# A change to a kernel

A Trainium2 kernel in Tile. Each change is traced through the code before it is run; then its result is given, and at the end why.

## The inputs

The reference program's inputs, by name, type and shape:

~~~text
x: float32 [16, 384, 16, 16]
L0_conv_qk_w: float32 [768, 384]
L0_conv_alpha: float32 [1, 12, 1, 1]
L0_conv_beta: float32 [1, 12, 1, 1]
L0_conv_gamma: float32 [1, 12, 1, 1]
L1_conv_dw_w: float32 [384, 1, 7, 7]
L1_conv_dw_b: float32 [384]
L1_conv_ln_g: float32 [384]
L1_conv_ln_b: float32 [384]
L1_conv_w1: float32 [384, 1536]
L1_conv_b1: float32 [1536]
L1_conv_grn_g: float32 [1536]
L1_conv_grn_b: float32 [1536]
L1_conv_w2: float32 [1536, 384]
L1_conv_b2: float32 [384]
L2_conv_fusion_w: float32 [384, 768]
L2_conv_fusion_b: float32 [384]
L2_conv_ln_w: float32 [384]
L2_conv_ln_b: float32 [384]
L3_conv_bn1_w: float32 [384]
L3_conv_bn1_b: float32 [384]
L3_conv_bn1_m: float32 [384]
L3_conv_bn1_v: float32 [384]
L3_conv_cw1: float32 [384, 384]
L3_conv_cb1: float32 [384]
L3_conv_dw: float32 [384, 1, 3, 3]
L3_conv_db: float32 [384]
L3_conv_bn2_w: float32 [384]
L3_conv_bn2_b: float32 [384]
L3_conv_bn2_m: float32 [384]
L3_conv_bn2_v: float32 [384]
L3_conv_cw2: float32 [384, 384]
L3_conv_cb2: float32 [384]
L3_conv_qkv_w: float32 [1152, 384]
L3_conv_proj_w: float32 [384, 384]
L3_conv_proj_b: float32 [384]
L3_conv_ln_w: float32 [384]
L3_conv_ln_b: float32 [384]
L3_conv_mlp_w1: float32 [384, 1536]
L3_conv_mlp_b1: float32 [1536]
L3_conv_mlp_w2: float32 [1536, 384]
L3_conv_mlp_b2: float32 [384]
~~~

## The kernel

This version passes the check below. Parts that the changes do not touch are left out, as marked.

~~~python
from contextlib import ExitStack
import concourse.bass as bass
import concourse.tile as tile
from concourse import mybir
from concourse.bass import ts
from concourse.masks import make_identity
from concourse._compat import with_exitstack
F32 = mybir.dt.float32
AF = mybir.ActivationFunctionType
ALU = mybir.AluOpType
AX = mybir.AxisListType
PSUM = bass.MemoryType.PSUM
DRAM = bass.MemoryType.DRAM
P = 128
C = 384
NC = C // P
NB = 2
NF = 8
HW = 16
S = HW * HW
N = NF * S
HD = 32
NPAIR = C // (2 * HD)
FF = 4 * C
NFC = FF // P
BLK = 512
NBLK = N // BLK
NIP = NBLK
NQC = N // P
PAIRED = (NB * NC - 1) * NBLK + 1
LEAD = (18 * NQC + 6, 20 * NQC + 6)
FIRST = NQC + 10
TURNS = (
# ... lines 34 to 42 left out
AFTER = ('hid', 0, 2, 1)
RANK = {
# ... lines 45 to 49 left out
SLACK = 0.142
JUNK = 2
ADDS = (4,) * 24
XB, YB, SB = 12, 2, 22
TB = BLK // P
RB = 2 * HW
HD3 = 48
MOST = 1e18
NJ = 4
PJ = 2 * HD3
NZ = PJ + 2 * NJ
MK = PJ + NJ * 2 * NJ
_VECS = [
# ... lines 63 to 70 left out
_WIDE = ["L1_b1", "L1_grn_g", "L1_grn_b", "L3_mlp_b1"]
_COL, _NCOL = {}, 0
# ... lines 73 to 79 left out
    def __init__(self, tc, engine):
        self.tc, self.engine, self.last = tc, engine, None
    def __getattr__(self, name):
        make = getattr(self.engine, name)
        def pinned(*args, **kw):
            self.last = self.tc.keep_in_program_order(make(*args, **kw))
            return self.last
        return pinned
LAG = {"PE": 0.2, "ACT": 0.14, "DVE": 0.12}
class Op:
    def __init__(self, engine, length, after=(), takes=(), gives=(), makes=None, lag=None, table=None):
        self.engine, self.length, self.after = engine, length, after
        self.lag = LAG.get(engine, 0.0) if lag is None else lag
        self.takes, self.gives, self.makes, self.table = takes, gives, makes, table
        self.ready = None
class Plan:
    def __init__(self, room):
        self.room = {tag: [0.0] * n for tag, n in room.items()}
        self.free_at = {e: 0.0 for e in ("PE", "ACT", "DVE", "SP")}
        self.made, self.table = {}, None
    def start(self, op):
        at = self.free_at.get(op.engine, 0.0)
        for a in op.after:
            a = a if isinstance(a, Op) else self.made.get(a)
            if a is None or a.ready is None:
                return None
# ... lines 106 to 114 left out
    def run(self, op):
        at = self.start(op)
# ... lines 117 to 121 left out
        if op.engine:
            self.free_at[op.engine] = at + op.length
        op.ready = at + op.length + op.lag
        for tag, n in op.gives:
            self.room[tag] = sorted(self.room[tag] + [op.ready] * n)
        if op.makes:
            self.made[op.makes] = op
        self.table = op.table or self.table
    def level(self, later):
        at = max(self.free_at.values())
        self.free_at = {e: at + later.get(e, 0.0) for e in self.free_at}
    def mark(self, key):
        self.made[key] = Op(None, 0.0, lag=0.0)
        self.made[key].ready = 0.0
    def step(self, task):
        if task.head is None or self.start(task.head) is None:
            return False
        self.run(task.head)
        task.advance()
        return True
    def holds(self, task, tag):
        return task.head is not None and not any(t == tag for t, _ in task.head.takes)
    def all(self, tasks, slack):
        while True:
            starts = []
            for t in tasks:
                at = None if t.head is None else self.start(t.head)
                if at is not None:
                    starts.append((at, t.rank, t))
            if not starts:
                assert all(t.head is None for t in tasks), [t.name for t in tasks if t.head]
                return
            first = min(starts, key=lambda s: s[:2])[0] + slack
            self.step(min((s for s in starts if s[0] <= first), key=lambda s: (s[1], s[0]))[2])
# ... lines 156 to 175 left out
def ahead(t):
    worst = gain = 0.0
    while (t + 1) % NQC:
        t += 1
        pe, dve = pace(t)
        gain += pe - dve
        worst = min(worst, gain)
    return worst
class Task:
    def __init__(self, name, rank, ops):
        self.name, self.rank, self.ops, self.rest = name, rank, ops, 0
        self.head = next(ops, None)
    def advance(self):
        self.head = next(self.ops, None)
def channel_means(dve, pool, X, cols, b, act=None):
    parts = pool.tile([P, NC, NBLK], F32, tag="parts", name=f"parts_{b}")
    gm = pool.tile([P, NC], F32, tag="gm", name=f"gm_{b}")
    def part(n):
        dve.tensor_reduce(parts[:, :, n], X[b][n], AX.X, ALU.add)
    def chunk(n, c):
        junk = pool.tile([P, BLK], F32, tag="junk", name=f"mean_{b}_{n}_{c}", bufs=1)
        act.activation(
            junk, X[b][n][:, c, :], AF.Identity, accum_out=parts[:, c, n : n + 1]
        )
    def whole():
        dve.tensor_reduce(gm, parts, AX.X, ALU.add)
        dve.scalar_tensor_tensor(gm, gm, -1.0 / N, cols("gamma"), ALU.mult, ALU.mult)
# ... lines 203 to 207 left out
def attention_general(tc, X, L0, block, col, cols, ident, first_loads):
    nc = tc.nc
    with ExitStack() as actx:
        wqp = actx.enter_context(tc.tile_pool(name="wqp", bufs=1))
        wqk_sb = wqp.tile([P, NC, 2, NC, P], F32, name="wqk_sb")
        first_loads(wqk_sb)
        vp = actx.enter_context(tc.tile_pool(name="vp", bufs=NQC))
        qkp = actx.enter_context(tc.tile_pool(name="qkp", bufs=2))
        ep = actx.enter_context(tc.tile_pool(name="ep", bufs=2))
        np_ = actx.enter_context(tc.tile_pool(name="np", bufs=4))
        sp = actx.enter_context(tc.tile_pool(name="sp", bufs=2))
        ps1 = actx.enter_context(tc.tile_pool(name="ps1", bufs=2, space=PSUM))
        ps2 = actx.enter_context(tc.tile_pool(name="ps2", bufs=2, space=PSUM))
        psa = actx.enter_context(tc.tile_pool(name="psa", bufs=2, space=PSUM))
        def bank(name):
            return ps1.tile([P, BLK], F32, tag="bank", name=name)
        for b in range(NB):
            V = []
            for t in range(NQC):
# ... lines 227 to 231 left out
                v = vp.tile([P, NPAIR, 3, HD], F32, tag="v", name=f"v_{b}_{t}")
# ... lines 233 to 243 left out
            for pr in range(NPAIR):
                g, half = pr // 2, pr % 2
                q = qkp.tile([P, N], F32, tag="q", name=f"q_{b}_{pr}")
                k = qkp.tile([P, N], F32, tag="k", name=f"k_{b}_{pr}")
# ... lines 248 to 271 left out
                mx = sp.tile([P, 2 * NQC, NBLK], F32, tag="mx", name=f"mx_{b}_{pr}")
# ... lines 273 to 283 left out
                nm = sp.tile([P, 2 * NQC], F32, tag="nm", name=f"nm_{b}_{pr}")
# ... lines 285 to 287 left out
                nmT = sp.tile([2 * NQC, P], F32, tag="nmT", name=f"nmT_{b}_{pr}")
                nc.vector.tensor_copy(nmT, nmp[: 2 * NQC, :P])
                for j in range(2):
                    nc.sync.dma_start(
                        q[64 * j + HD : 64 * j + HD + 1, :].rearrange(
                            "o (t p) -> o t p", p=P
# ... lines 294 to 296 left out
                for n in range(NBLK):
                    av = psa.tile([P, BLK], F32, tag="av", name=f"av_{b}_{pr}_{n}")
                    for t in range(NQC):
                        st = ps2.tile([P, 2, BLK], F32, tag="st", name=f"st_{b}_{pr}_{n}_{t}")
# ... lines 301 to 309 left out
                        e = ep.tile([P, 2, BLK], F32, tag="e", name=f"e_{b}_{pr}_{n}_{t}")
# ... lines 311 to 319 left out
                    if half == 0:
                        va[n] = np_.tile([P, BLK], F32, tag="va", name=f"va_{b}_{g}_{n}")
                        dn[n] = np_.tile([P, BLK], F32, tag="dn", name=f"dn_{b}_{g}_{n}")
# ... lines 323 to 326 left out
                    if half == 1:
                        xg = np_.tile([P, BLK], F32, tag="xg", name=f"xg_{b}_{g}_{n}", bufs=1)
# ... lines 329 to 334 left out
                        )
                        nc.vector.reciprocal(dn[n], dn[n])
                        nc.vector.tensor_tensor(va[n], va[n], dn[n], ALU.mult)
                        nc.vector.scalar_tensor_tensor(
                            L0[b][n][:, g, :], va[n], col("beta", g), xg, ALU.mult, ALU.add
                        )
def attention(tc, X, xt, L0, block, small, col, cols, ones, load_qk, banks, fill, bound):
# ... lines 342 to 344 left out
    with ExitStack() as actx:
        pool = lambda name, bufs, **kw: actx.enter_context(tc.tile_pool(name=name, bufs=bufs, **kw))
        wqk_sb = pool("wqp", 1).tile([P, NC, 2, NC, P], F32, name="wqk_sb")
# ... lines 348 to 350 left out
        op = pool("op", 2)
        pb = pool("pb", 8, space=PSUM, reuse_waits="tile")
        dp = pool("dp", 2, space=DRAM)
        def bank(name):
            return pb.tile([P, BLK], F32, tag="bank", name=name)
        banks.append(bank)
        fill(-1)
        def projections(b, g):
            made = {w: [None] * NBLK for w in "qkv"}
            u = b * NC + g
            def qk(j, n, pp):
                w = "qk"[j]
                for c in range(NC):
                    pe.matmul(
                        pp,
                        wqk_sb[:, g, j, c, :],
                        X[b][n][:, c, :],
                        start=(c == 0),
                        stop=(c == NC - 1),
                    )
                o = made[w][n] = small(f"{w}_{u}_{n}")
                return lambda: act.copy(o, pp)
            def values(n):
                o = made["v"][n] = small(f"v_{u}_{n}")
                nc.sync.dma_start(o, xt[b, g, n])
            def key(n, pp):
                values(n)
                return qk(1, n, pp)
# ... lines 379 to 383 left out
        def unit(u, made, gm):
# ... lines 385 to 388 left out
            def scores(n, t):
                es = ep.tile([P, 4, BLK], F32, tag="e", name=f"e_{u}_{n}_{t}")
# ... lines 391 to 403 left out
            def weighted(n, t, es):
# ... lines 405 to 417 left out
                elif at == 1:
                    summed = sp.tile([P, 4, BLK], F32, tag="s", name=f"s_{u}_{n}_{t}")
# ... lines 420 to 440 left out
                if end:
                    va = op.tile([P, BLK], F32, tag="va", name=f"va_{u}_{n}")
                    act.activation(va, acc["av"], AF.Copy, scale=1.0)
                    xg = op.tile([P, BLK], F32, tag="xg", name=f"xg_{u}_{n}")
# ... lines 445 to 450 left out
            def weights(n, t, summed, at):
                if t == adds[n] - 1 and at.start == 0:
                    acc["dn"] = bank(f"dn_{u}_{n}")
                for h in range(4):
                    pe.matmul(
                        acc["dn"][HD * h : HD * (h + 1), at],
                        ones[:, :HD],
                        summed[:, h, at],
                        start=(t == adds[n] - 1 and at.start == 0),
                        stop=(t == NQC - 1),
                    )
            def finish(n, va, xg):
# ... lines 463 to 465 left out
                sums = op.tile([P, BLK], F32, tag="sums", name=f"sums_{u}_{n}", bufs=1)
                act.activation(sums, acc["dn"], AF.Identity, accum_out=bound[:, 0, k : k + 1])
                away = dp.tile([4, BLK], F32, tag="away", name=f"away_{u}_{n}")
                nc.sync.dma_start(away, sums[0:P:HD, :])
                few = op.tile([P, BLK // HD], F32, tag="few", name=f"few_{u}_{n}")
                nc.sync.dma_start(few, away.rearrange("h (j k) -> (h j) k", j=HD))
                r = op.tile([P, BLK], F32, tag="r", name=f"r_{u}_{n}", bufs=1)
                def invert():
                    dve.reciprocal(few, few)
                    back = dp.tile([P, BLK // HD], F32, tag="back", name=f"back_{u}_{n}")
                    nc.sync.dma_start(back, few)
                    for h in range(4):
                        nc.sync.dma_start(
                            r[ts(h, HD)],
                            back[ts(h, HD)]
                            .rearrange("j k -> (j k)")
                            .unsqueeze(0)
                            .to_broadcast([HD, BLK]),
                        )
                def scale():
                    dve.tensor_tensor(va, va, r, ALU.mult)
                def put():
                    dve.scalar_tensor_tensor(
                        L0[b][n][:, g, :], va, col("beta", g), xg, ALU.mult, ALU.add
                    )
                def check():
                    junk = op.tile([P, BLK // HD], F32, tag="bit", name=f"bit_{u}_{n}", bufs=1)
                    act.activation(junk, few, AF.Identity, accum_out=bound[:, 1, k : k + 1])
                first = (k + 1) * NQC + (0 if k < PAIRED else 2)
                for i, f in ((2, invert), (4, check), (6, scale), (7, put)):
# ... lines 496 to 501 left out
        def project(name, steps):
            for copy in [f(bank(f"{name}_{i}")) for i, f in enumerate(steps)]:
                copy()
            return 2.7 * len(steps)
# ... lines 506 to 508 left out
        before = None
# ... lines 510 to 557 left out
):
    nc = tc.nc
    fast = unsafe is not None
    const = ctx.enter_context(tc.tile_pool(name="const", bufs=1))
    blocks = ctx.enter_context(tc.tile_pool(name="blocks", bufs=XB))
    def block(name, tag="x"):
        return blocks.tile([P, NC, BLK], F32, tag=tag, name=name, bufs=XB if tag == "x" else YB)
    X = {b: [block(f"x_{b}_{n}") for n in range(NBLK)] for b in range(NB)}
    vec = const.tile([P, _NCOL], F32, name="vec")
    mk = const.tile([P, MK + C], F32, name="mk")
    def load_x(b, n):
        nc.sync.dma_start(X[b][n], x[b, n])
    def load_qk(t, groups=range(NC)):
        for g in groups:
            nc.sync.dma_start(t[:, g], wqk[g])
    def first_loads(t):
        load_qk(t, [0])
        for n in range(NBLK):
            load_x(0, n)
        load_qk(t, range(1, NC))
        nc.sync.dma_start(mk, masks)
        for n in range(NBLK):
            load_x(1, n)
    nc.scalar.dma_start(vec, vecs)
    ident = const.tile([P, P], F32, name="ident")
    make_identity(nc, ident)
    ones = const.tile([P, P], F32, name="ones")
    nc.vector.memset(ones, 1.0)
    def col(name, c, k=0):
        at, n = _COL[name]
        return vec[:, at + c * n + k : at + c * n + k + 1]
    def cols(name, n=NC):
        at, _ = _COL[name]
        return vec[:, at : at + n]
    def constant(value, name):
        t = const.tile([P, 1], F32, name=name)
        nc.vector.memset(t, value)
        return t
    eps6, eps5 = constant(1e-6, "eps6"), constant(1e-5, "eps5")
    minus1, half1 = constant(-1.0, "minus1"), constant(0.5, "half1")
    bn = []
    for k, bias in (("L3_bn1_", None), ("L3_bn2_", "L3_db")):
        sc = const.tile([P, NC], F32, name=f"sc_{k}")
        sh = const.tile([P, NC], F32, name=f"sh_{k}")
        nc.scalar.activation(sc, cols(k + "v"), AF.Sqrt, bias=eps5)
        nc.vector.reciprocal(sc, sc)
        nc.vector.tensor_tensor(sc, sc, cols(k + "w"), ALU.mult)
        if bias is None:
            nc.vector.tensor_scalar(sh, cols(k + "m"), -1.0, None, ALU.mult)
        else:
            nc.vector.tensor_tensor(sh, cols(bias), cols(k + "m"), ALU.subtract)
        nc.vector.tensor_tensor(sh, sh, sc, ALU.mult)
        nc.vector.tensor_tensor(sh, sh, cols(k + "b"), ALU.add)
        bn.append((sc, sh))
    (sc1, sh1), (sc2, sh2) = bn
    dw3 = const.tile([P, NC, 9], F32, name="dw3")
    nc.vector.tensor_tensor(
        dw3,
        cols("L3_dw", 9 * NC).rearrange("p (c k) -> p c k", k=9),
        sc2.unsqueeze(2).to_broadcast([P, NC, 9]),
        ALU.mult,
    )
    fb = const.tile([P, NC], F32, name="fb")
    cb1 = const.tile([P, NC], F32, name="cb1")
    bound = const.tile([P, 2, NB * NC * NBLK], F32, name="bound")
    pe, act, dve = (InOrder(tc, e) for e in (nc.tensor, nc.scalar, nc.vector))
    banks = []
    pools = {}
    def open_pool(name, bufs, **kw):
        pools[name] = ctx.enter_context(tc.tile_pool(name=name, bufs=bufs, **kw))
    def small(name):
        return pools["s"].tile([P, BLK], F32, tag="s", name=name)
    def mm(name):
        return banks[-1](name)
    def load(pool, name, src, shape, pn=P):
        t = pools[pool].tile([P, *shape], F32, tag=pool, name=name)
        nc.sync.dma_start(t[:pn], src.rearrange("(k p) o -> p k o", p=pn))
        return t
    def vector(n, **kw):
        return Op("DVE", 0.07 + 0.00104 * n, **kw)
    def fused(n, **kw):
        return Op("DVE", 0.13 + 0.00104 * n, **kw)
    def scalar(n, columns=0, **kw):
        return Op("ACT", 0.04 + 0.00086 * n + 0.1 * columns, **kw)
    def tensor(n, **kw):
        return Op("PE", 0.00168 * n, **kw)
    plan = Plan({"s": SB, "mm": 8, "x": XB - 2 * NBLK, "y": YB, "wa": NC, "wb": NC})
    L0 = {b: [None] * NBLK for b in range(NB)}
    Y, W = {}, {}
    FG = FF // NC
    NG = FG // P
    def weights(pool, w, k, first):
        yield Op("SP", 2.5, takes=[(pool, 1)], makes=(pool, first, k), lag=0.0 if pool == "wa" and first + k == 0 else 3.0)
        W[pool, first, k] = (
            load(pool, f"{pool}_{first}_{k}", w[:, ts(k, FG)], (NC, FG))
            if pool == "wa"
            else load(pool, f"{pool}_{first}_{k}", w[ts(k, FG), :], (NG, C))
        )
    def middle_weights():
        W["fw"] = []
        for k in range(2):
            yield Op("SP", 2.0, makes=("fw", k), lag=3.0)
            W["fw"].append(load("wm", f"fw_{k}", fusion_wT[ts(k, C), :], (NC, C)))
        for name, src in (("ca", cw1T), ("cb", cw2T)):
            yield Op("SP", 2.0, makes=name, lag=3.0)
            W[name] = load("wm", name, src, (NC, C))
        W["qkv"] = []
        for k in range(3):
            yield Op("SP", 2.0, makes=("qkv", k), lag=3.0)
            W["qkv"].append(load("wm", f"qkv_{k}", qkv_wT[:, ts(k, C)], (NC, C)))
        yield Op("SP", 2.0, makes="pw", lag=3.0)
        W["pw"] = load("wp", "pw", proj_wT, (NC, C))
    def fusion_bias():
        yield tensor(NC, takes=[("mm", 1)])
        pm = mm("pm")
        pe.matmul(pm[:, :NC], ones, cols("L2_fusion_b"), start=True, stop=True)
        fm = pools["tiny"].tile([P, 1], F32, tag="fm1", name="fm1")
        yield vector(NC, gives=[("mm", 1)])
        dve.tensor_reduce(fm, pm[:, :NC], AX.X, ALU.add)
        yield vector(NC)
        dve.scalar_tensor_tensor(
            fb, fm.to_broadcast([P, NC]), -1.0 / C, cols("L2_fusion_b"), ALU.mult, ALU.add
        )
    def prepare():
        for k in range(2):
            fw = pools["tiny"].tile([P, NC], F32, tag="fm", name=f"fm_{k}")
            yield vector(NC * C, after=[("fw", k)])
            dve.tensor_reduce(fw, W["fw"][k], AX.X, ALU.add)
            yield vector(NC)
            dve.tensor_scalar(fw, fw, 1.0 / C, None, ALU.mult)
            yield vector(NC * C, makes=("fw ready", k))
            dve.tensor_tensor(
                W["fw"][k], W["fw"][k], fw.unsqueeze(2).to_broadcast([P, NC, C]), ALU.subtract
            )
        yield tensor(9 * 200, after=["ca"], takes=[("mm", 1)])
        pb = mm("pb1")
        for c in range(NC):
            for k in range(NC):
                pe.matmul(
                    pb[:, c : c + 1],
                    W["ca"][:, k, ts(c, P)],
                    sh1[:, k : k + 1],
                    start=(k == 0),
                    stop=(k == NC - 1),
                )
        yield vector(NC, gives=[("mm", 1)])
        dve.tensor_tensor(cb1, pb[:, :NC], cols("L3_cb1"), ALU.add)
        yield vector(NC * C, makes="ca ready")
        dve.tensor_tensor(
            W["ca"], W["ca"], sc1.unsqueeze(2).to_broadcast([P, NC, C]), ALU.mult
        )
    def safety():
        yield vector(2 * NB * NC * NBLK, after=[("hid", 0, 1, 0)])
        top = pools["tiny"].tile([P, 1], F32, tag="top", name="top")
        dve.tensor_reduce(top, bound, AX.XY, ALU.max)
        yield tensor(P, takes=[("mm", 1)])
        pt = mm("pt")
        pe.transpose(pt[:1, :P], top, ident)
        yield vector(P, gives=[("mm", 1)])
        flag = pools["tiny"].tile([1, 1], F32, tag="flag", name="flag")
# ... lines 718 to 722 left out
    def depthwise(y, src, weight, bias, taps, last, **kw):
# ... lines 724 to 728 left out
        for dy in range(-r, r + 1):
            h0, h1 = max(0, -dy), HW - max(0, dy)
            for dx in range(-r, r + 1):
# ... lines 732 to 735 left out
                end = dy == r and dx == r
                prev = fused((h1 - h0) * (c1 - c0), after=[prev], makes=last if end else None)
                yield prev
                dve.scalar_tensor_tensor(
# ... lines 740 to 746 left out
    def together(*parts):
        parts = [[next(p), p] for p in parts]
        while parts:
            for p in list(parts):
                yield p[0]
                p[0] = next(p[1], None)
                if p[0] is None:
                    parts.remove(p)
    def convolutions():
        todo = [[(0, 0, 0)], [(0, 1, 0)], [(0, 0, 1)], [(0, 0, 2)], [(0, 1, 1), (0, 1, 2)]]
        todo += [[(b, i, c) for c in range(NC)] for b in range(NB) for i in range(NBLK)][YB:]
        for chunks in todo:
            for b, i, c in chunks:
                if c == 0:
                    tag = "y" if b == 0 or i < YB else "x"
                    after = [] if tag == "y" else [AFTER]
                    yield Op(None, 0.0, after=after, takes=[(tag, 1)], lag=0.0)
                    Y[b, i] = block(f"y_{b}_{i}", tag)
            yield from together(
                *(
                    depthwise(
                        Y[b, i][:, c, :],
                        L0[b][i][:, c, :],
                        lambda k, c=c: col("L1_dw_w", c, k),
                        col("L1_dw_b", c),
                        7,
                        ("y", b, i, c),
                        after=[("l0", b, i, c)],
                    )
                    for b, i, c in chunks
                )
            )
    def paired(t):
        return t.rearrange("p (s f) -> p s f", f=2)
    def wide(t):
        return t.unsqueeze(1).to_broadcast([P, NC, BLK])
    def centred(d, src, name, after):
        a = vector(BLK, after=after, takes=[("s", 3)])
        yield a
        s = [small(f"s{k}_{name}") for k in range(NC)]
        dve.tensor_tensor(s[0], src[:, 0, :], src[:, 1, :], ALU.add)
        a = vector(BLK, after=[a])
        yield a
        dve.tensor_tensor(s[0], s[0], src[:, 2, :], ALU.add)
        m = tensor(BLK, after=[a], takes=[("mm", 1)])
        yield m
        su = mm(f"su_{name}")
        pe.matmul(su, ones, s[0], start=True, stop=True)
        a = fused(NC * BLK, after=[m], gives=[("mm", 1)])
        yield a
        dve.scalar_tensor_tensor(d, wide(su), -1.0 / C, src, ALU.mult, ALU.add)
        return s, a
    def scaled(d, eps, name, after, s=None):
        sq = []
        for c in range(NC):
            sq.append(scalar(BLK, after=after, takes=[("s", 3)] if c == 0 and not s else []))
            yield sq[c]
            if not s:
                s = [small(f"s{k}_{name}") for k in range(NC)]
            act.activation(s[c], d[:, c, :], AF.Square)
        a = sq[0]
        for c in range(1, NC):
            a = vector(BLK, after=[a, sq[c]])
            yield a
            dve.tensor_tensor(s[0], s[0], s[c], ALU.add)
        m = tensor(BLK, after=[a], takes=[("mm", 1)])
        yield m
        sv = mm(f"sv_{name}")
        pe.matmul(sv, ones, s[0], start=True, stop=True)
        a = scalar(BLK, 1, after=[m], gives=[("mm", 1)], table="sqrt")
        yield a
        act.activation(s[1], sv, AF.Sqrt, scale=1.0 / C, bias=eps)
        a = Op("DVE", 3.27, after=[a])
        yield a
        dve.reciprocal(s[1], s[1])
        a = vector(NC * BLK, after=[a], gives=[("s", 3)])
        yield a
        dve.tensor_tensor(d, d, wide(s[1]), ALU.mult)
        return a
    def affine(d, w, b, after):
        made = []
        for c in range(NC):
            made.append(scalar(BLK, 2, after=[after]))
            yield made[c]
            act.activation(
                d[:, c, :], d[:, c, :], AF.Identity, scale=col(w, c), bias=col(b, c)
            )
        return made
    def hidden(d, first, bias, name, after, turn, done, last, extra=None):
        hid, made = [], []
        for f in range(NFC):
            k = f // NG
            m = tensor(
                NC * BLK,
                after=[*after, ("wa", first, k)] + ([turn] if f == 0 and turn else []),
                takes=[("mm", 1), ("s", 1)],
                gives=[("wa", 1)] if last and f % NG == NG - 1 else [],
                makes=done if f == NFC - 1 else None,
            )
            yield m
            ph = mm(f"ph_{name}_{f}")
            h = small(f"hid_{name}_{f}")
            for c in range(NC):
                pe.matmul(
                    ph,
                    W["wa", first, k][:, c, ts(f % NG, P)],
                    d[:, c, :],
                    start=(c == 0),
                    stop=(c == NC - 1),
                )
            g = scalar(BLK, 1, after=[m], gives=[("mm", 1)], table="gelu")
            yield g
            act.activation(h, ph, AF.Gelu, bias=cols(bias, NFC)[:, f : f + 1])
            hid.append(h)
            made.append(g)
            if extra:
                yield from extra(f, h)
        return hid, made
    def second(hid, first, name, ready, last, before=None):
        po = []
        for f in range(NFC):
            k = f // NG
            after = [ready[f]] if before is None else [(yield from before(f))]
            m = tensor(
                NC * BLK,
                after=after + [("wb", first, k)],
                takes=[("mm", NC)] if f == 0 else [],
                gives=[("s", 1)] + ([("wb", 1)] if last and f % NG == NG - 1 else []),
            )
            yield m
            if f == 0:
                po = [mm(f"po_{name}_{c}") for c in range(NC)]
            for c in range(NC):
                pe.matmul(
                    po[c],
                    W["wb", first, k][:, f % NG, ts(c, P)],
                    hid[f],
                    start=(f == 0),
                    stop=(f == NFC - 1),
                )
        return po, m
    def layer1(b, i):
        n = f"l1_{b}_{i}"
        at, before, last = turns[b, i, 0]
        s, a = yield from centred_later(n, b, i)
        y = Y.pop((b, i))
        a = yield from scaled(y, eps6, n, [a], s)
        ds = yield from affine(y, "L1_ln_g", "L1_ln_b", a)
        gx = pools["tiny"].tile([P, 2, NFC], F32, tag="gx", name=f"gx_{n}")
        squares = []
        def norms(f, h):
            for k in range(2):
                sq = Op("ACT", 0.43 + 0.13 * (k == 0))
                yield sq
                junk = pools["tiny"].tile([P, S], F32, tag="junk", name=f"junk_{n}_{f}_{k}", bufs=JUNK)
                act.activation(
                    junk, paired(h)[:, :, k], AF.Square, accum_out=gx[:, k, f : f + 1]
                )
            squares.append(sq)
        hid, _ = yield from hidden(
            y, at, "L1_b1", n, ds, before, ("hid", b, i, 0), last, norms
        )
        a = scalar(2 * NFC, after=squares[-1:], table="sqrt")
        yield a
        act.activation(gx, gx, AF.Sqrt)
        a = vector(2 * NFC, after=[a], gives=[("y" if b == 0 or i < YB else "x", 1)])
        yield a
        gs = pools["tiny"].tile([P, 2], F32, tag="gs", name=f"gs_{n}")
        dve.tensor_reduce(gs, gx, AX.X, ALU.add)
        m = tensor(120, after=[a], takes=[("mm", 1)])
        yield m
        pg = mm(f"pg_{n}")
        pe.matmul(pg[:, :2], ones, gs, start=True, stop=True)
        ready = Op("DVE", 0.9, after=[m], gives=[("mm", 1)])
        yield ready
        gm = pools["tiny"].tile([P, 2], F32, tag="gmean", name=f"gmean_{n}")
        dve.tensor_scalar(gm, pg[:, :2], 1.0 / FF, 1e-6, ALU.mult, ALU.add)
        dve.reciprocal(gm, gm)
        for k in range(2):
            dve.scalar_tensor_tensor(
                gx[:, k, :],
                gx[:, k, :],
                gm[:, k : k + 1],
                cols("L1_grn_g", NFC),
                ALU.mult,
                ALU.mult,
            )
        dve.tensor_scalar(gx, gx, 1.0, None, ALU.add)
        def normed(f):
            a = Op("ACT", 2 * 0.51, after=[ready])
            yield a
            for k in range(2):
                h = paired(hid[f])[:, :, k]
                act.activation(
                    h,
                    h,
                    AF.Identity,
                    scale=gx[:, k, f : f + 1],
                    bias=cols("L1_grn_b", NFC)[:, f : f + 1],
                )
            return a
        po, m = yield from second(hid, at, n, None, last, normed)
        for c in range(NC):
            yield fused(
                BLK, after=[m], gives=[("mm", 1)], makes=("x1", b, i) if c == NC - 1 else None
            )
            xv = L0[b][i][:, c, :]
            dve.scalar_tensor_tensor(xv, po[c], col("L1_b2", c), xv, ALU.add, ALU.add)
    def centred_later(n, b, i):
        a = Op(None, 0.0, after=[("y", b, i, c) for c in range(NC)], lag=0.0)
        yield a
        return (yield from centred(Y[b, i], Y[b, i], n, [a]))
    def sobel(xv, t, ex, ey, after):
        rows = lambda t: t.rearrange("p c (h w) -> p (c h) w", w=RB)
        xs, tr = rows(xv), rows(t)
        n = NC * BLK
        made = [vector(n, after=after)]
        yield made[-1]
        dve.tensor_tensor(tr[:, :, 2 : RB - 2], xs[:, :, 4:], xs[:, :, : RB - 4], ALU.subtract)
        yield vector(2 * NC * HW, after=after)
        dve.tensor_copy(tr[:, :, :2], xs[:, :, 2:4])
        made.append(vector(2 * NC * HW, after=after))
        yield made[-1]
        dve.tensor_scalar(tr[:, :, RB - 2 :], xs[:, :, RB - 4 : RB - 2], -1.0, None, ALU.mult)
        yield vector(NC * RB, after=made)
        dve.tensor_scalar(ex[:, :, :RB], t[:, :, :RB], 2.0, None, ALU.mult)
        a = fused(n, after=made)
        yield a
        dve.scalar_tensor_tensor(
            ex[:, :, RB:], t[:, :, RB:], 2.0, t[:, :, : BLK - RB], ALU.mult, ALU.add
        )
        x = vector(n, after=[a])
        yield x
        dve.tensor_tensor(ex[:, :, : BLK - RB], ex[:, :, : BLK - RB], t[:, :, RB:], ALU.add)
        yield vector(2 * NC * HW, after=[a])
        dve.tensor_scalar(tr[:, :, :2], xs[:, :, :2], 2.0, None, ALU.mult)
        a = fused(n, after=[x])
        yield a
        dve.scalar_tensor_tensor(
            tr[:, :, 2:], xs[:, :, 2:], 2.0, xs[:, :, : RB - 2], ALU.mult, ALU.add
        )
        a = vector(n, after=[a])
        yield a
        dve.tensor_tensor(tr[:, :, : RB - 2], tr[:, :, : RB - 2], xs[:, :, 2:], ALU.add)
        y = [vector(n, after=[a])]
        yield y[-1]
        dve.tensor_tensor(
            ey[:, :, RB : BLK - RB], t[:, :, 2 * RB :], t[:, :, : BLK - 2 * RB], ALU.subtract
        )
        y.append(vector(NC * RB, after=[a]))
        yield y[-1]
        dve.tensor_copy(ey[:, :, :RB], t[:, :, RB : 2 * RB])
        y.append(vector(NC * RB, after=[a]))
        yield y[-1]
        dve.tensor_scalar(
            ey[:, :, BLK - RB :], t[:, :, BLK - 2 * RB : BLK - RB], -1.0, None, ALU.mult
        )
        return [x], y
    def layer2(b, i):
        n = f"l2_{b}_{i}"
        a = Op(None, 0.0, after=[("x1", b, i)], takes=[("x", 3)], lag=0.0)
        yield a
        xv = L0[b][i]
        t, ex, ey = (block(f"{k}_{n}") for k in ("t", "ex", "ey"))
        edges = yield from sobel(xv, t, ex, ey, [a])
        made = []
        for c in range(NC):
            for k, e in enumerate((ex, ey)):
                m = tensor(
                    NC * BLK,
                    after=[*edges[k], ("fw ready", k)],
                    takes=[("mm", 1)] if k == 0 else [],
                )
                yield m
                if k == 0:
                    pf = mm(f"pf_{n}_{c}")
                for j in range(NC):
# ... lines 1024 to 1034 left out
        for c in range(NC):
# ... lines 1036 to 1039 left out
            )
        yield vector(NC * BLK, after=[g], gives=[("x", 3)], makes=("x2", b, i))
        dve.tensor_tensor(xv, xv, t, ALU.add)
    def layer3a(b, i):
        n = f"l3a_{b}_{i}"
        a = Op(None, 0.0, after=[("x2", b, i), "ca ready", "cb"], takes=[("x", 2)], lag=0.0)
        yield a
        h, g = block(f"h_{n}"), block(f"g_{n}")
        made = []
        for c in range(NC):
            m = tensor(NC * BLK, after=[a], takes=[("mm", 1)])
# ... lines 1051 to 1077 left out
        for c in range(NC):
# ... lines 1079 to 1087 left out
            yield fused(
                BLK,
                after=[m],
                gives=[("mm", 1)] + ([("x", 2)] if c == NC - 1 else []),
                makes=("x3", b, i) if c == NC - 1 else None,
            )
            xv = L0[b][i][:, c, :]
            dve.scalar_tensor_tensor(xv, pd, col("L3_cb2", c), xv, ALU.add, ALU.add)
    def phi(o, t, s, pn, m):
        s = s[:pn, : t.shape[-1]]
        a = scalar(t.shape[-1], 1, after=[m], gives=[("mm", 1)])
        yield a
        act.activation(s, t, AF.Square, bias=minus1[:pn])
        a = scalar(t.shape[-1], 1, after=[a], table="exp")
        yield a
        act.activation(o, s, AF.Exp, scale=-0.5, bias=half1[:pn])
        return a
    def layer3b(b, i):
        n = f"l3b_{b}_{i}"
        xv = L0[b][i]
        a = Op(
            None, 0.0, after=[("x3", b, i), ("qkv", 2), "pw"], takes=[("s", 9)], lag=0.0
        )
        yield a
        kvs, sums = [], []
        for k in range(2):
# ... lines 1114 to 1121 left out
                    made.append(tensor(NC * C, after=[a], takes=[("mm", 1)]))
# ... lines 1123 to 1146 left out
            m = tensor(8 * 101, after=waits, takes=[("mm", 1)])
# ... lines 1148 to 1162 left out
            dve.tensor_tensor(
                kv[:PJ, :, :PJ],
                pkv[:PJ, :, :PJ],
                mk[:PJ, :PJ].unsqueeze(1).to_broadcast([PJ, NJ, PJ]),
                ALU.mult,
            )
# ... lines 1169 to 1177 left out
            m = tensor(NC * BLK, takes=[("mm", 1)])
# ... lines 1179 to 1206 left out
        m = tensor(4 * 270, after=[*sums, *queries], takes=[("mm", 1)])
# ... lines 1208 to 1223 left out
        act.activation(z[:PJ], pz[:PJ], AF.Identity, bias=eps6[:PJ])
        a = Op("DVE", 3.27, after=[a])
        yield a
        dve.reciprocal(z[:PJ], z[:PJ])
        m = tensor(600, after=[a], takes=[("mm", NC)])
        yield m
# ... lines 1230 to 1241 left out
            p = tensor(2 * 260, takes=[("mm", 1)])
# ... lines 1243 to 1250 left out
                        paired(qp[j])[:PJ, :, k],
                        start=True,
                        stop=True,
                    )
            a = vector(BLK, after=[a, p], gives=[("mm", 1)])
            yield a
            dve.tensor_tensor(qp[c], pn, zs, ALU.mult)
            ao.append(a)
        for c in range(NC):
            m = tensor(
                NC * BLK, after=ao, takes=[("mm", 1)], gives=[("s", 9)] if c == NC - 1 else []
            )
            yield m
            pp = mm(f"pp_{n}_{c}")
            for k in range(NC):
                pe.matmul(
                    pp, W["pw"][:, k, ts(c, P)], qp[k], start=(k == 0), stop=(k == NC - 1)
                )
            yield fused(
                BLK, after=[m], gives=[("mm", 1)], makes=("x4", b, i) if c == NC - 1 else None
            )
            xc = xv[:, c, :]
            dve.scalar_tensor_tensor(xc, pp, col("L3_proj_b", c), xc, ALU.add, ALU.add)
    def layer3c(b, i):
        n = f"l3c_{b}_{i}"
        a = Op(None, 0.0, after=[("x4", b, i)], takes=[("x", 1)], lag=0.0)
        yield a
        d = block(f"d_{n}")
        s, a = yield from centred(d, L0[b][i], n, [a])
        a = yield from scaled(d, eps5, n, [a], s)
        ds = yield from affine(d, "L3_ln_w", "L3_ln_b", a)
        at, before, last = turns[b, i, 1]
        hid, made = yield from hidden(
            d, at, "L3_mlp_b1", n, ds, before, ("hid", b, i, 1), last
        )
        po, m = yield from second(hid, at, n, made, last)
        for c in range(NC):
            a = fused(
                BLK,
                after=[m],
                takes=[("s", 1)],
                gives=[("mm", 1)] + ([("x", 2)] if c == NC - 1 else []),
            )
            yield a
            o = small(f"o_{n}_{c}")
            dve.scalar_tensor_tensor(
                o, po[c], col("L3_mlp_b2", c), L0[b][i][:, c, :], ALU.add, ALU.add
            )
            yield Op("SP", 0.1, after=[a], gives=[("s", 1)], lag=2.5)
            nc.sync.dma_start(out[b, i, ts(c, P), :], o)
    turns, before = {}, None
    for at, (k, group) in enumerate(TURNS):
        for b, i in group:
            turns[b, i, k] = (at, before, (b, i) == group[-1])
            before = ("hid", b, i, k)
    bias = Task("bias", 0, fusion_bias())
    conv = Task("conv", RANK["conv"], convolutions())
    def rank(kind, b, i):
        return RANK[kind][b][i]
    def chain(*parts):
        for p in parts:
            yield from p
    tasks = []
    for b in range(NB):
        for i in range(NBLK):
            tasks.append(Task(f"mid_{b}_{i}", rank("mid", b, i), chain(layer2(b, i), layer3a(b, i), layer3b(b, i))))
            tasks.append(Task(f"l3c_{b}_{i}", rank("l3c", b, i), layer3c(b, i)))
            tasks.append(Task(f"l1_{b}_{i}", rank("l1", b, i), layer1(b, i)))
    leads = [next(t for t in tasks if t.name == f"l1_0_{i}") for i in range(YB)]
    if fast:
        open_pool("s", SB)
        open_pool("tiny", 2)
        lag = 0.0
        def fill(t, added=0.0):
            nonlocal lag
            if t < 0:
                while plan.step(bias):
                    pass
                return
            if added is None:
                for task in leads:
                    if task.head.table:
                        plan.step(task)
                return
            if t % NQC == 9 and t > NQC:
                u, i = divmod(t // NQC - 1, NBLK)
                plan.mark(("l0", u // NC, i, u % NC))
            length, work = pace(t)
            free = length + added - work - lag
            for task, start in zip((*leads, conv), (*LEAD, FIRST)):
                if task.rest > t or t < start:
                    continue
                before = None
                while task is not conv or ("y", 0, YB - 1, NC - 1) not in plan.made:
                    op = task.head
                    if op.table:
                        break
                    if before and before.engine != op.engine:
                        task.rest = t + 1 + (before.engine == "DVE")
                        break
                    if op.engine == "DVE":
                        bank = any(tag == "mm" for tag, _ in op.gives)
                        left = free - op.length
                        if (free < 0.4 or left + ahead(t) < -2.5) and not bank:
                            break
                        free -= op.length + 0.12 * (before in op.after)
                    if not plan.holds(task, "wa") or not plan.step(task):
                        break
                    if op.engine in ("ACT", "PE"):
                        before = op
                        if task.head.engine == "ACT" and task is not conv:
                            task.rest = t + 1
                            break
                    elif op.engine:
                        before = op
            lag = max(0.0, -free)
        attention(
            tc, X, xt, L0, block, small, col, cols, ones, first_loads, banks, fill, bound
        )
    else:
        attention_general(tc, X, L0, block, col, cols, ident, first_loads)
        open_pool("s", SB)
        open_pool("tiny", 2)
    open_pool("wa", NC, reuse_waits="tile")
    open_pool("wb", NC, reuse_waits="tile")
    open_pool("wm", 7, reuse_waits="tile")
    open_pool("wp", 1, reuse_waits="tile")
    open_pool("mm", 8, space=PSUM, reuse_waits="tile")
    banks[:] = [lambda name: pools["mm"].tile([P, BLK], F32, tag="mm", name=name)]
    if not fast:
        while plan.step(bias):
            pass
    plan.level({"DVE": 8.0, "ACT": 5.0})
    for b in range(NB):
        for i in range(NBLK):
            for c in range(NC):
                plan.mark(("l0", b, i, c))
    mlps = [(w1, w2), (mlp_w1, mlp_w2)]
    def mlp_weights(pool, which):
        return Task(
            f"{pool}_{which[0]}",
            0,
            chain(
                *(
                    weights(pool, mlps[TURNS[s][0]][pool == "wb"], k, s)
                    for s in which
                    for k in range(NC)
                )
            ),
        )
    loads = [mlp_weights("wa", [0]), mlp_weights("wb", [0]), Task("wm", 0, middle_weights())]
    loads += [mlp_weights(pool, range(1, len(TURNS))) for pool in ("wa", "wb")]
    tasks = loads + [Task("prepare", 1, prepare())] + tasks + [conv]
    if fast:
        tasks.append(Task("safety", 99, safety()))
    plan.all(tasks, SLACK)
_OUT = ((NB, NIP, C, BLK), "float32")
def _layout(i):
    import numpy as np
    def rows(v):
        return np.ascontiguousarray(v)
    a = {}
    x = np.asarray(i["x"]).reshape(NB, NIP, 2, NC, P, HW, HW)
    x = x.transpose(0, 1, 4, 3, 5, 6, 2).reshape(NB, NBLK, P, NC, BLK)
    a["x"] = rows(x)
    x = x.reshape(NB, NBLK, P, NC, TB, P).transpose(0, 3, 1, 5, 4, 2)
    a["xt"] = rows(x).reshape(NB, NC, NBLK, P, BLK)
    w = np.asarray(i["L0_conv_qk_w"]).reshape(2, NC, P, NC, P)
    a["wqk"] = rows(w.transpose(1, 4, 0, 3, 2))
    def perch(name):
        v = np.asarray(i[name])
        if name in ("L0_conv_alpha", "L0_conv_beta", "L0_conv_gamma"):
            v = np.repeat(v.reshape(-1), HD)
        v = v.reshape(-1, P, v.size // (NFC * P if v.size == FF else C))
        return v.transpose(1, 0, 2).reshape(P, -1)
    full = {n: "L0_conv_" + n for n in ("alpha", "beta", "gamma")}
    names = [n for n, _ in _VECS] + _WIDE
    a["vecs"] = rows(
        np.concatenate(
            [perch(full.get(n) or n.replace("_", "_conv_", 1)) for n in names], axis=1
        )
    )
    a["w1"] = rows(i["L1_conv_w1"])
    a["w2"] = rows(i["L1_conv_w2"])
    a["fusion_wT"] = rows(np.asarray(i["L2_conv_fusion_w"]).T)
    a["cw1T"] = rows(np.asarray(i["L3_conv_cw1"]).T)
    a["cw2T"] = rows(np.asarray(i["L3_conv_cw2"]).T)
    order = np.concatenate(
        [np.r_[c * PJ : (c + 1) * PJ, NC * PJ + c * HD : NC * PJ + (c + 1) * HD] for c in range(NC)]
    )
    a["qkv_wT"] = rows(np.asarray(i["L3_conv_qkv_w"])[[*order, *range(C, 3 * C)]].T)
    a["proj_wT"] = rows(np.asarray(i["L3_conv_proj_w"]).T[order])
    a["mlp_w1"] = rows(i["L3_conv_mlp_w1"])
    a["mlp_w2"] = rows(i["L3_conv_mlp_w2"])
    heads = np.kron(np.eye(2, dtype=np.float32), np.ones((HD3, 1), np.float32))
    own = np.zeros((PJ, NJ, NJ, 2), np.float32)
# ... lines 1447 to 1453 left out
def kernel(**inputs):
# ... lines 1455 to 1459 left out
    for name, a in _layout(inputs).items():
        arrays[f"in_{name}_dram"] = a
        args.append(
            nc.dram_tensor(
# ... lines 1464 to 1467 left out
    args.append(
        nc.dram_tensor(
# ... lines 1470 to 1472 left out
    with tile.TileContext(nc) as tc:
        with tc.tile_pool(name="choice", bufs=1) as pool:
            unsafe = pool.tile([1, 1], mybir.dt.int32, name="unsafe")
# ... lines 1476 to 1484 left out
~~~

## The check

Each version is built for the chip and then run in the instruction-level simulator with its race detector on. The run must end, and the outputs must be finite and agree with the reference within bounds. A version can fail by a data race, a semaphore race, a deadlock, NaN or inf, wrong values, a read of memory that it has not written, or a refusal by the build. The simulator fills memory that was never written with NaN and refuses most reads of bytes that still belong to an earlier tile. Tile gives a tile its slot at its first write; tiles of one tag take their slots in the order in which the code first writes them, while other ready work may be reordered; a deadlock over slots is found when the kernel is built. The race detector takes semaphore waits and drains, with what follows from them, as order. Queue order serves between TensorE's matmuls and transposes, except in the row-tile case below; on another engine it does not order a compute instruction's write after an earlier compute instruction's read, whatever the distance. It also counts as data races, when nothing orders them, two engines on one PSUM bank and 32-partition quadrant, reads included; two matmuls from different row tiles of one tiling mode into one bank and quadrant; and two Pool instructions in which different Q7 cores both read or both write the same 16 partitions, the cores being counted from each operand's start partition. A wait on an engine's compute instruction covers its earlier compute instructions. Most reads of SBUF or PSUM bytes last written under another tensor's name are refused, padding included.

## Change 1, to the kernel above

~~~diff
--- before.py
+++ after.py
@@ -641,7 +641,7 @@
         return Op("ACT", 0.04 + 0.00086 * n + 0.1 * columns, **kw)
     def tensor(n, **kw):
         return Op("PE", 0.00168 * n, **kw)
-    plan = Plan({"s": SB, "mm": 8, "x": XB - 2 * NBLK, "y": YB, "wa": NC, "wb": NC})
+    plan = Plan({"s": SB, "mm": 8, "x": XB - 2 * NBLK, "y": YB, "wa": NC, "wb": NC, "gx": 2})
     L0 = {b: [None] * NBLK for b in range(NB)}
     Y, W = {}, {}
     FG = FF // NC
@@ -816,9 +816,22 @@
         a = scalar(BLK, 1, after=[m], gives=[("mm", 1)], table="sqrt")
         yield a
         act.activation(s[1], sv, AF.Sqrt, scale=1.0 / C, bias=eps)
-        a = Op("DVE", 3.27, after=[a])
-        yield a
-        dve.reciprocal(s[1], s[1])
+        a = Op("SP", 0.8, after=[a], lag=3.2)
+        yield a
+        few = pools["tiny"].tile([P, BLK // P], F32, tag="few", name=f"few_{name}")
+        away = pools["away"].tile([1, BLK], F32, tag="away", name=f"away_{name}")
+        nc.sync.dma_start(away, s[1][:1])
+        nc.sync.dma_start(few, away.rearrange("o (p k) -> (o p) k", p=P))
+        a = Op("DVE", 0.1, after=[a])
+        yield a
+        dve.reciprocal(few, few)
+        a = Op("SP", 0.8, after=[a], lag=3.4)
+        yield a
+        back = pools["away"].tile([P, BLK // P], F32, tag="back", name=f"back_{name}")
+        nc.sync.dma_start(back, few)
+        nc.sync.dma_start(
+            s[1], back.rearrange("p k -> (p k)").unsqueeze(0).to_broadcast([P, BLK])
+        )
         a = vector(NC * BLK, after=[a], gives=[("s", 3)])
         yield a
         dve.tensor_tensor(d, d, wide(s[1]), ALU.mult)
@@ -892,6 +905,7 @@
         y = Y.pop((b, i))
         a = yield from scaled(y, eps6, n, [a], s)
         ds = yield from affine(y, "L1_ln_g", "L1_ln_b", a)
+        yield Op(None, 0.0, after=ds, takes=[("gx", 1)], lag=0.0)
         gx = pools["tiny"].tile([P, 2, NFC], F32, tag="gx", name=f"gx_{n}")
         squares = []
         def norms(f, h):
@@ -948,7 +962,10 @@
         po, m = yield from second(hid, at, n, None, last, normed)
         for c in range(NC):
             yield fused(
-                BLK, after=[m], gives=[("mm", 1)], makes=("x1", b, i) if c == NC - 1 else None
+                BLK,
+                after=[m],
+                gives=[("mm", 1)] + ([("gx", 1)] if c == NC - 1 else []),
+                makes=("x1", b, i) if c == NC - 1 else None,
             )
             xv = L0[b][i][:, c, :]
             dve.scalar_tensor_tensor(xv, po[c], col("L1_b2", c), xv, ALU.add, ALU.add)
@@ -1320,6 +1337,7 @@
     if fast:
         open_pool("s", SB)
         open_pool("tiny", 2)
+        open_pool("away", 2, space=DRAM)
         lag = 0.0
         def fill(t, added=0.0):
             nonlocal lag
@@ -1371,6 +1389,7 @@
         attention_general(tc, X, L0, block, col, cols, ident, first_loads)
         open_pool("s", SB)
         open_pool("tiny", 2)
+        open_pool("away", 2, space=DRAM)
     open_pool("wa", NC, reuse_waits="tile")
     open_pool("wb", NC, reuse_waits="tile")
     open_pool("wm", 7, reuse_waits="tile")
~~~

### Trace

1. The hunks, in order.
- Hunk 1: the `Plan` gains a room `"gx": 2`. This is Python bookkeeping that shapes issue order.
- Hunk 2, in `scaled`: `dve.reciprocal(s[1], s[1])` is replaced by four SP DMAs and a small reciprocal. New tiles are `few` (pool `tiny`, tag `few`, [128, 4] fp32), `away` (DRAM, [1, 512]) and `back` (DRAM, [128, 4]). `s[1]` ([128, 512], tag `s`) gains a DMA reader and a DMA writer.
- Hunk 3: `layer1` takes one `gx` before allocating the `gx` tile.
- Hunk 4: `layer1` gives `gx` back on the last fused add.
- Hunks 5 and 6: pool `away` (DRAM, 2 buffers) is opened on the fast and on the general path.

2. Does the round trip compute the same values? `pe.matmul(sv, ones, s[0], ...)` with an all-ones stationary gives every partition the same column sums. After `act.activation(s[1], sv, AF.Sqrt, ...)` all 128 rows of `s[1]` are equal, so row 0 holds everything. `away[0, j] = s[1][0, j]`. The view `"o (p k) -> (o p) k"` with p = 128 gives k = 4, so `few[p, k] = away[4p + k]`: partition 0 takes 0..3, partition 64 takes 256..259, partition 127 takes 508..511. `back[p, k] = few[p, k]`, and `"p k -> (p k)"` restores index 4p + k. The broadcast writes `1/s[1][0, j]` into all rows. The result equals the old reciprocal element by element.

3. Are the operands legal? All reshapes are on the DRAM side; the SBUF sides are `s[1][:1]`, `few` and `s[1]`, with partitions in dim 0. The Trainium skill, page "DMA: Bandwidth & Descriptors", allows a source to repeat as a broadcast and forbids only a destination that names an element twice; `s[1]` is named once per element. No cast is involved, so the SP queue serves. The broadcast has 128 runs of 2 KiB, and `few` has 128 runs of 16 bytes, far below 65,535 descriptors per engine. No DMA touches PSUM. The reciprocal is a DVE op on SBUF fp32.

4. Who writes each new name before its first read? `away` is fully written (512 values) by the first DMA and read by the second. `few` is fully written by the second DMA, then read and rewritten by DVE. `back` is fully written before the broadcast reads it. The same DMA page warns that sharing a queue does not order two DMAs. The order here comes from Tile's dependency tracking on pool tiles, and `away` and `back` are pool tiles. The broadcast's write of `s[1]` follows the read of row 0 through the chain `away`, `few`, `back`, and follows the ACT write through the same chain. `dve.tensor_tensor(d, d, wide(s[1]), ...)` reads a tracked tile after the DMA.

5. Does tag `few` clash with attention's `few`? That one lives in pool `op` with shape [128, 16]; the new one is in `tiny`. The DRAM tags `away` and `back` in attention are in `dp`. The pools differ, so no slots are shared. SBUF growth is two slots of 16 bytes plus padding; the full total cannot be formed from the printed lines.

6. Can the unplanned tag `few` deadlock at its two slots? `away` is written and read inside one step, both on SP, so its lifetime is two adjacent DMAs. `back` is the same. `few` lives across three steps: write, reciprocal, read into `back`. A third `scaled` could issue its `few` write while two are live. Planned time between the write and the last read is 0.8 + 3.2 + 0.1 + 0.12, about 4.2 units. Three tasks would need to finish their Sqrt inside that window. Each needs, beforehand, two DVE adds and, where `centred` runs first, a fused op of 0.13 + 0.00104 × 1536 ≈ 1.7 units. Three inside 4.2 units is tight, but `plan.all` may postpone a low-rank task, so the question is what follows if it happens.

7. Follow that case. Task C's DMA into `few` needs the slot of task A, released by A's `dma_start(back, few)`. `nc.sync` is not wrapped in `InOrder`, so A's DMA may be placed ahead of C's. A's DMA needs A's pinned `dve.reciprocal`. C's reciprocal is also pinned and needs C's `few`. A cycle arises if C's reciprocal is issued before A's and B's. With one slot released by B after B's reciprocal, C proceeds if the slot is taken from the free pool. For such a cycle, C must overtake two tasks that both stand ready at a 0.1-unit DVE op, earlier than C. `all` picks by rank only among starts within `SLACK = 0.142` of the earliest. A and B are ready before C by at least the 0.8 SP length, yet all starts equalise at `free_at["DVE"]` when DVE is busy. The cycle is possible, but needs three concurrent `scaled` calls and an adverse rank; `RANK` and `TURNS` are left out.

8. Is the `gx` room balanced? Each `layer1` takes one and gives one; eight calls, room 2, matching `open_pool("tiny", 2)`. The give sits after `second`, whose `normed` holds the last reads of `gx`. The tile is therefore free by the give. A planning stall would need both holders to wait on a third task's hidden layer. A holder waits on `turn`, the previous `hid` in `TURNS`. If two later tasks took `gx` before an earlier one, the assert in `all` would fire. Convolutions are produced in order (0,0), (0,1), (0,2) and on, so `layer1` tasks likely reach `affine` in that order. `AFTER = ('hid', 0, 2, 1)` gates `y` for later blocks, which keeps them further behind. The rest of `TURNS` is not printed.

9. How does `fill` treat the new ops? The two leads advance during attention. SP ops fall in `elif op.engine: before = op`, and the next DVE op breaks on the engine change, so the reciprocal is issued in a later tick. Only two leads run, matching two `few` slots. The `gx` op has engine None: `before.engine != op.engine` may break once, then the step runs with room 2 for two leads. After it `task.head` is the first hidden matmul, and `holds(task, "wa")` behaves as before. The pool `away` is opened before `attention` is called, so it exists when a lead first uses it; on the general path no lead runs before the pool opens.

10. What goes with the removed line? Only the ACT-to-DVE wait on `s[1]` and the DVE-to-DVE wait, both replaced by the chain of step 4. The changed plan reorders issue, while `mm`, `s`, `x` and `y` takes and gives are unchanged.

11. Weighing. No fault is certain. The possible ones are a slot deadlock over `few` (step 7) and a planning stall over `gx` (step 8), both dependent on unprinted ranks. The riskiest new access is the broadcast DMA into `s[1]`, ordered after the row-0 read by the chain through `nc.sync.dma_start(back, few)`. The forecast is a pass.

Verdict before the run: it passes the check (chance of passing: 72 in 100).

### Result

The version passed the check.

## Why change 1 passed

A near version deadlocked:

~~~text
DeadlockException: Deadlock detected!
Tile wa_7_0_32345 (needed by I-32346, InstDMACopy from kernel.py::634) is waiting for a slot of tag 'wa' of pool 'wa' (bufs=3); all of that tag's slots are held by wa_6_0_31330, wa_6_1_31428, wa_6_2_31517.
Tile wb_7_0_32696 (needed by I-32697, InstDMACopy from kernel.py::634) is waiting for a slot of tag 'wb' of pool 'wb' (bufs=3); all of that tag's slots are held by wb_6_0_31602, wb_6_1_31635, wb_6_2_31671.
Tile gx_l1_1_3_31882 (needed by I-32133, InstActivation from kernel.py::85) is waiting for a slot of tag 'gx' of pool 'tiny' (bufs=2); all of that tag's slots are held by gx_l1_1_1_30670, gx_l1_1_2_31469.
[cut]
~~~

From that version to this one:

~~~diff
--- before.py
+++ after.py
@@ -642,5 +642,5 @@
     def tensor(n, **kw):
         return Op("PE", 0.00168 * n, **kw)
-    plan = Plan({"s": SB, "mm": 8, "x": XB - 2 * NBLK, "y": YB, "wa": NC, "wb": NC})
+    plan = Plan({"s": SB, "mm": 8, "x": XB - 2 * NBLK, "y": YB, "wa": NC, "wb": NC, "gx": 2})
     L0 = {b: [None] * NBLK for b in range(NB)}
     Y, W = {}, {}
@@ -906,4 +906,5 @@
         a = yield from scaled(y, eps6, n, [a], s)
         ds = yield from affine(y, "L1_ln_g", "L1_ln_b", a)
+        yield Op(None, 0.0, after=ds, takes=[("gx", 1)], lag=0.0)
         gx = pools["tiny"].tile([P, 2, NFC], F32, tag="gx", name=f"gx_{n}")
         squares = []
@@ -962,5 +963,8 @@
         for c in range(NC):
             yield fused(
-                BLK, after=[m], gives=[("mm", 1)], makes=("x1", b, i) if c == NC - 1 else None
+                BLK,
+                after=[m],
+                gives=[("mm", 1)] + ([("gx", 1)] if c == NC - 1 else []),
+                makes=("x1", b, i) if c == NC - 1 else None,
             )
             xv = L0[b][i][:, c, :]
~~~

The weak place is tag `gx` in pool `tiny`, which has two slots. `pe`, `act` and `dve` are wrapped in `InOrder`, so they keep the order in which `plan` steps the tasks. The deciding rule comes from the check and the message, not from a skill page: a tile takes its slot at its first write and waits if all are held.

`gx` is first written by the `AF.Square` with `accum_out=gx[:, k, f : f + 1]` and last read in `normed`, both on `act`. In the near version nothing counts `gx`: `gx_l1_1_3_31882`, needed by the activation I-32133, waits while `gx_l1_1_1_30670` and `gx_l1_1_2_31469` hold both slots. The holders' remaining `act` reads likely stand behind I-32133; the message is cut before it names them. The `wa_7_0` and `wb_7_0` waits are likely consequences.

`"gx": 2` with `takes=[("gx", 1)]` stops a third `layer1` until a holder gives back. `gives=[("gx", 1)]` comes after `second`, hence after every `normed` read, so a third write is always issued behind those reads.

The starting kernel has the same `gx` lines uncounted. Only its issue order protected them, and the new SP ops in `scaled` likely shifted that order. The chip: not run.

The trace in hindsight. Step 8 decided it: room 2 equals the slots of `tiny`, and the give follows the last read in `normed`. It treated the room as a possible planning stall, however, and never showed the deadlock that the room prevents. Step 11 ranked the broadcast into `s[1]` as riskiest, while the near version failed on `gx`. Steps 7 and 8 rested on the left-out `RANK` and `TURNS`. The pass settles both open doubts for this schedule: no slot cycle over `few`, and no stall at the assert in `all`. Tag `few` remains uncounted by `Plan`.

To carry over. When a change alters the op lengths of a hand-made plan whose engines are pinned in program order, list the long-lived tags that the plan does not count. For each, check that no more than `bufs` tiles can be first written before the last read of an earlier one is issued.
